# A change to a kernel

A Trainium2 kernel in raw Bass. Each change is traced through the code before it is run; then its result is given, and at the end why.

## The inputs

From the reference program:

~~~python
kernel_name = 'mk_perceiver_d1_seqx_r2_88ca54'
~~~

The reference program's inputs, by name, type and shape:

~~~text
x: float32 [8, 64, 512]
ctx_1024: float32 [8, 512, 512]
L0_xattn_w_cq: float32 [512]
L0_xattn_b_cq: float32 []
L0_xattn_w_c: float32 [512]
L0_xattn_b_c: float32 []
L0_xattn_w_q: float32 [512]
L0_xattn_b_q: float32 []
L0_xattn_W_l: float32 [512, 2048]
L0_xattn_b_l: float32 [512]
L0_attn_Wqkv_w: float32 [1536, 512]
L0_attn_Wqkv_b: float32 [1536]
L0_attn_conv_w: float32 [512, 512, 3]
L0_attn_conv_b: float32 [512]
L0_attn_out_w: float32 [512, 512]
L0_attn_out_b: float32 [512]
L0_ffn_gate_w: float32 [14, 512]
L0_ffn_w1: float32 [14, 512, 1024]
L0_ffn_b1: float32 [14, 1024]
L0_ffn_w2: float32 [14, 1024, 512]
L0_ffn_b2: float32 [14, 512]
~~~

## The kernel

This version passes the check below. Parts that the changes do not touch are left out, as marked.

~~~python
from contextlib import ExitStack
import concourse.bass as bass
from concourse import mybir
F32 = mybir.dt.float32
F32R = mybir.dt.float32r
I32 = mybir.dt.int32
U32 = mybir.dt.uint32
BF16 = mybir.dt.bfloat16
ALU = mybir.AluOpType
ACT = mybir.ActivationFunctionType
AX = mybir.AxisListType
P = 128
B, S = 8, 64
D = 512
# ... lines 15 to 17 left out
NT = N // P
H, DH = 16, 32
HR = P // DH
E, F = 14, 1024
# ... lines 22 to 35 left out
def perceiver_kernel(nc, t, out):
    ctx = ExitStack()
    with ctx:
# ... lines 39 to 49 left out
        ones_bf = sb("ones_bf", [P, P], BF16); before_bf = sb("before_bf", [P, P], BF16)
        before = sb("before", [P, P])
# ... lines 52 to 67 left out
        cn, cn_hi = overlaid("cn", "cn_hi", [P, NT, D])
# ... lines 69 to 136 left out
        top = sb("top", [P, NT, 8]); topi = sb("topi", [P, NT, 8], U32); topf = sb("topf", [P, NT, 2])
        wsum = sb("wsum", [P, NT]); wk = sb("wk", [P, NT, 2])
        oh = sb("oh", [P, 2, NT, E]); wsel = sb("wsel", [P, NT, E])
        wtmp = sb("wtmp", [P, NT, E]); wselT = sb("wselT", [ROWS3, NT, P], F32R)
        sel = sb("sel", [P, NT, E], BF16); sel_before = sb("sel_before", [P, NT, E], BF16)
        offset = sb("offset", [P, E]); beyond = sb("beyond", [P, E]); level = sb("level", [P, MORE])
        more = sb("more", [P, E, MORE]); made = sb("made", [P, E, MORE]); far = sb("far", [P, E])
        slot = sb("slot", [P, E])
        slot_c = sb("slot_c", [P, 2, E]); key = sb("key", [P, E, MORE]); base_slot = sb("base_slot", [P, 2])
        slot_k = sb("slot_k", [P, 2, NT]); slot_i = sb("slot_i", [P, 2, NT], I32)
        rank = sb("rank", [P, 2]); rel, inb, ww = (sb(v, [P, 2, 2, NT]) for v in ("rel", "inb", "ww")); lpos = sb("lpos", [P, 2, NT]); lw = sb("lw", [P, 2, NT]); wgot = sb("wgot", [P, 2, NT])
        G = 3 * FT // 4
        CH = G // 2
        c_hi_all = c_hi[:, :, :].rearrange("p k n -> p (k n)")
        w2_hi = [[A2r[:, 6144:7168], A2r[:, 7168:8192], wqkv_lo_flat[:, 4096:5120]],
                 [c_hi_all[:, 0:1024], c_hi_all[:, 1024:2048], wqkv_lo_flat[:, 5120:6144]]]
        h_hi = [v[:, 0:G * P].rearrange("p (f n) -> p f n", f=G) for v in (A2r[:, 1024:2048], att_r[:, :])]
        h_lo = A2r[:, 3072:5120].rearrange("p (u f n) -> p u f n", u=2, f=FT)[:, :, 0:G, :]
        c_hi_flat = c_hi[:, :, :].rearrange("p k n -> p (k n)")
        c_raw_flat = c_raw[:, :, :].rearrange("p k n -> p (k n)")
        ahead = [[wqkv_lo_flat[:, 0:F], wqkv_lo_flat[:, F:2 * F], A2r[:, 0:F], A2r[:, F:2 * F]],
                 [c_hi_flat[:, 0:F], c_hi_flat[:, F:2 * F],
                  w1_lo[:, 1, 2 * F:3 * F], w1_lo[:, 1, 3 * F:4 * F]]]
        ahead_raw = [[wqkv_flat[:, 0:F], wqkv_flat[:, F:2 * F], A2[:, 0:F], A2[:, F:2 * F]],
                     [c_raw_flat[:, 0:F], c_raw_flat[:, F:2 * F],
                      w1[:, 1, 2 * F:3 * F], w1[:, 1, 3 * F:4 * F]]]
        ahead_hi = [[wqkv_lo_flat[:, (2 + k) * F:(3 + k) * F] for k in range(KT)],
                    [w1_lo[:, 0, 0:F], w1_lo[:, 0, F:2 * F], w1_hi[:, 1, 2 * F:3 * F], w1_hi[:, 1, 3 * F:4 * F]]]
        wsel3 = att_f[:, 0:NT * ROWS3].rearrange("p (t e) -> p t e", t=NT)
        spread_rows = (attT[:, :, :], att[:, :].rearrange("p (t n) -> p t n", t=NT))
        slots_c = A2[:, 4096:4096 + 2 * (NT - 1) * E].rearrange("p (c t e) -> p c t e", c=2, t=NT - 1)
        bm, bv = (A2[:, at:at + OVER * E * MORE].rearrange("p (o i) -> p o i", o=OVER) for at in (6144, 6656))
        cnt = c2q[:, 3 * P:3 * P + NT * 2 * E].rearrange("p (t e) -> p t e", t=NT)
        blk_f = sb("blk_f", [P, 2, MAX_BLOCKS]); blk_i = sb("blk_i", [P, 2, MAX_BLOCKS], I32)
        steps = sb("steps", [P, 4])
        np_f = sb("np_f", [P, 4]); np_s = sb("np_s", [P, 2]); pairs_i = sb("pairs_i", [P, 2], I32)
        b1_sb = sb("b1_sb", [P, 2, FT])
        banks = ctx.enter_context(nc.psum_tensor("banks", [P, 8, 512], F32))
        pb = [banks[:, i, :] for i in range(8)]
        Z = pb[0:4]
# ... lines 177 to 183 stand in the diff
        x_in = [sem(f"x_in{n}") for n in range(NT)]
        qkv_high, qk_low, c_low = map(sem, ("qkv_high", "qk_low", "c_low"))
        wl_high, wl_low = sem("wl_high"), sem("wl_low")
        part_high = [sem(f"part_high{q}") for q in range(4)]; part_low = [sem(f"part_low{q}") for q in range(4)]
        conv_high, conv_low, pool_low, o_low = map(sem, ("conv_high", "conv_low", "pool_low", "o_low"))
        part_taken = sem("part_taken")
        q2c_taken, small_in = sem("q2c_taken"), sem("small_in")
        first_psum, zeros_ready = sem("first_psum"), sem("zeros_ready")
        wqkv_in, conv_in, wo_in, params_in = map(sem, ("wqkv_in", "conv_in", "wo_in", "params_in"))
        ctxT_in, ctxN_in = sem("ctxT_in"), sem("ctxN_in")
        wl_in = [sem(f"wl_in{i}") for i in range(4)]
        wl_first_in = [sem(f"wl_first_in{i}") for i in range(2)]
        w1_in, w2_in, b1_in = ([sem(f"{w}_in{u}") for u in range(2)] for w in ("w1", "w2", "b1"))
        consts, pool_step = sem("consts"), sem("pool_step")
        dve_step = sem("dve_step")
        normed, var_ready, root_ready = sem("normed"), sem("var_ready"), sem("root_ready")
        cT_psum, cT_ready, cw_ready = sem("cT_psum"), sem("cT_ready"), sem("cw_ready")
        s_psum, nmax_ready, exp_done, r_psum = map(sem, ("s_psum", "nmax_ready", "exp_done", "r_psum"))
        aT_psum, aT_ready, cq_psum, c2q_ready = map(sem, ("aT_psum", "aT_ready", "cq_psum", "c2q_ready"))
        c2qT_psum, c2qT_ready, cc_ready = map(sem, ("c2qT_psum", "c2qT_ready", "cc_ready"))
        m_ready, mT_psum, msub_ready, mexp_done = map(sem, ("m_ready", "mT_psum", "msub_ready", "mexp_done"))
        mn_ready, mn_psum, batt_ready, q2c_psum = map(sem, ("mn_ready", "mn_psum", "batt_ready", "q2c_psum"))
        cqT_ready, z_psum, pads_ready = sem("cqT_ready"), sem("z_psum"), sem("pads_ready")
        v_ready, fill_taken = sem("v_ready"), sem("fill_taken")
        filled = sem("filled")
        vx_in = [sem(f"vx_in{n}") for n in range(NT)]
        half_scored, sc_psum, sub_ready, pexp_done = map(sem, ("half_scored", "sc_psum", "sub_ready", "pexp_done"))
        hrec_ready, pr_ready, pT_psum, pT_ready = map(sem, ("hrec_ready", "pr_ready", "pT_psum", "pT_ready"))
        o_psum, o_ready, out_psum, out_taken = map(sem, ("o_psum", "o_ready", "out_psum", "out_taken"))
        lg_psum, lg_taken, lexp_done = map(sem, ("lg_psum", "lg_taken", "lexp_done"))
        top_ready = sem("top_ready")
        before_ready, last_psum, last_taken = sem("before_ready"), sem("last_psum"), sem("last_taken")
        count_taken = sem("count_taken")
        lastT_psum, last_ready, slot_row_made = sem("lastT_psum"), sem("last_ready"), sem("slot_row_made")
        sel_ready, count_psum, wsel_ready, wselT_psum = map(sem, ("sel_ready", "count_psum", "wsel_ready", "wselT_psum"))
        slots_ready, blocks_ready, scattered = map(sem, ("slots_ready", "blocks_ready", "scattered"))
        zero_made, rows_zeroed = sem("zero_made"), sem("rows_zeroed")
        gather_turn, spread_ready = sem("gather_turn"), sem("spread_ready")
        ahead_in = [sem(f"ahead_in{i}") for i in range(4)]
        next_in = [sem(f"next_in{u}") for u in range(2)]
        xg_in = [sem(f"xg_in{u}") for u in range(2)]
        hi_ready, lo_ready, xT_hi = sem("hi_ready"), sem("lo_ready"), sem("xT_hi")
        xT_psum, xT_ready, h_psum, hpre_ready = map(sem, ("xT_psum", "xT_ready", "h_psum", "hpre_ready"))
        hT_psum, gelu_done, y_psum = map(sem, ("hT_psum", "gelu_done", "y_psum"))
        y_taken = sem("y_taken")
        gelu_half, h_high, h_low = sem("gelu_half"), sem("h_high"), sem("h_low")
        w2_high, w2_low = sem("w2_high"), sem("w2_low")
        y_free = [sem(f"y_free{u}") for u in range(2)]
        y_gathered = [[sem(f"y_gathered{n}_{c}") for c in range(2)] for n in range(NT)]
        half_psum, half_taken = sem("half_psum"), sem("half_taken")
        clipped, out_stored = sem("clipped"), sem("out_stored")
        final_ready, final_last = sem("final_ready"), sem("final_last")
# ... lines 236 to 243 stand in the diff
        FILLS = BEFORE + [("v", 0), ("qk", 1, 0), ("qk", 1, 2), ("qk", 1, 4), ("qk", 1, 6),
                          ("v", 1), ("v", 2), ("v", 3)] + [
                              ("conv", p, k) for p in range(2) for k in range(KT)]
        def piece(*what):
            return FILLS.index(what)
        def conv_half(i):
            return CONV_ORDER[i // 2], slice(2 * (i % 2), 2 * (i % 2) + 2), slice(
                KT * CONV_ORDER[i // 2] + 2 * (i % 2), KT * CONV_ORDER[i // 2] + 2 * (i % 2) + 2)
        def pieces(part, n):
            return parts_ahead[:, n - 1] if part == 0 and n else parts[:, part]
        def source(part, n):
            return (cT[:, :, tile(n)], c2qT, ccT, cqT)[part]
        def sixth(i):
            return slice(D * i // 2, D * (i + 1) // 2)
        def sixth_hi(i):
            return qkv_hi[i // 2][:, :, D * (i % 2) // 2:D * (i % 2 + 1) // 2]
        def wl_half(i):
            at = KT * WL_ORDER[i // 2] + KT * (i % 2) // 2
            return slice(at, at + KT // 2)
        WL_ORDER = (0, 3, 1, 2)
        def pair_count(eng):
            eng.wait_ge(blocks_ready, 1)
            return eng.value_load(pairs_i[0:1, 0:1], min_val=E // 2, max_val=MAX_BLOCKS // 2)
        def expert_of(eng, b):
            return eng.value_load(blk_i[0:1, 0, bass.ds(b, 1)], min_val=0, max_val=E - 1)
        def rows_of(eng, b):
            return eng.value_load(blk_i[0:1, 1, bass.ds(b, 1)], min_val=0, max_val=ROW_BLOCKS - 1)
        @block.sync
        def _(sp):
            def load_x(n):
                sp.dma_start(x_res[:, n, :], t["x"][tile(n), :]).then_inc(x_in[n], 16)
            def load_ctxT(n):
                sp.wait_ge(s_psum, n)
                for j in range(2):
                    sp.dma_start(ctxT[:, j], t["ctxT"][2 * n + j]) \
                        .then_inc(ctxT_in, 16)
            def load_ctxN(n):
                if n:
                    sp.wait_ge(cq_psum, n)
                for j in range(2):
# ... lines 284 to 382 left out
        def _(act):
            act.dma_start(small[:, :], t["small"]).then_inc(small_in, 16)
            def copy_cT(l, n):
                act.wait_ge(cT_psum, NT * l + n + 1)
                nc.scalar.activation((c_hi if l == 1 else cT)[:, :, tile(n)], turn_bank(l, n)[:, :].rearrange(
                    "p (k n) -> p k n", k=KT), ACT.Copy).then_inc(cT_ready, 1)
            def widen_first():
                act.wait_ge(small_in, 16)
                act.wait_ge(cT_ready, 1)
# ... lines 392 to 397 left out
            def high_first():
                act.wait_ge(cT_psum, 1)
# ... lines 400 to 410 left out
            def high_part(part, n):
                if part == 0:
                    act.wait_ge(cT_ready, n + 1)
# ... lines 414 to 428 left out
            def turn_weights(n):
# ... lines 430 to 432 left out
                nc.scalar.activation(attT[:, :, :], TR[:, :].rearrange("p (k n) -> p k n", k=KT),
# ... lines 434 to 437 left out
            def copy_c2qT(n):
                act.wait_ge(c2qT_psum, n + 1)
                nc.scalar.activation(c2qT, TR[:, :].rearrange("p (k n) -> p k n", k=KT),
# ... lines 441 to 511 left out
            def exponentials(m):
                act.wait_ge(sub_ready, m + 1)
# ... lines 514 to 676 left out
        def _(pool):
# ... lines 678 to 693 left out
            nc.gpsimd.memset(ones_bf[:, :], 1.0).then_inc(consts, 1)
# ... lines 695 to 733 left out
            for n in range(NT):
                pool.wait_ge(slots_ready, n + 1)
                for c in range(2):
                    pool.indirect_dma_start(rows_dram, bass.IndirectOffsetOnAxis(ap=slot_i[:, c, n:n + 1], axis=0),
                                            cn[:, n, :], None).then_inc(scattered, 16)
# ... lines 739 to 761 left out
        def _(dve):
# ... lines 763 to 770 left out
            def norm_by_root(n):
                dve.wait_ge(root_ready, 2 + n)
                link(nc.vector.reciprocal(rstd[:, n:n + 1], sd[:, n:n + 1]))
                nc.vector.tensor_scalar(cn[:, n, :], x_res[:, n, :], mv[:, n, 0:1], rstd[:, n:n + 1],
                                        ALU.subtract, ALU.mult).then_inc(normed, 1)
            def norm(n):
# ... lines 777 to 787 left out
                nc.vector.tensor_scalar(cn[:, n, :], x_res[:, n, :], mv[:, n, 0:1], r,
# ... lines 789 to 803 left out
            def normalise(n):
                nc.vector.tensor_scalar(cn[:, n, :], x_res[:, n, :], mv[:, n, 0:1], rstd[:, n:n + 1],
# ... lines 806 to 810 left out
            def widen(n):
                dve.wait_ge(cT_ready, n + 1)
# ... lines 813 to 845 left out
            def norm_sums(n):
# ... lines 847 to 849 left out
                nc.vector.tensor_scalar(c2q[:, :], CQ[:, :], arec[:, n:n + 1], None, ALU.mult) \
# ... lines 851 to 876 left out
            def add_z(n):
                dve.wait_ge(z_psum, n + 1)
                link(nc.vector.tensor_tensor(x_res[:, n, :], Z[n][:, :], x_res[:, n, :], ALU.add))
                norm(n)
            def low_c(n):
                dve.wait_ge(cT_ready, NT + n + 1)
# ... lines 883 to 895 left out
            dve.wait_ge(cT_ready, 1)
# ... lines 897 to 972 left out
            def softmax(m):
# ... lines 974 to 979 left out
                nc.vector.tensor_tensor(sco[:, u], scores, hmax[:, :].unsqueeze(2).to_broadcast([P, H, S]),
                                        ALU.subtract).then_inc(sub_ready, 1)
# ... lines 982 to 987 left out
            def take_out(m):
                n = m % NT
                dve.wait_ge(o_psum, 2 * m + 2)
                for w in range(2):
# ... lines 992 to 997 left out
                    nc.vector.tensor_tensor(dst, src, bias, ALU.add).then_inc(o_ready, 1)
                if m >= NT:
                    return
                for w in range(2):
                    dve.wait_ge(o_ready, 2 * m + w + 1)
                    for hp in range(2):
                        k, b = w + 2 * hp, 2 * (n % 2)
                        at = 2 * P * w + P * hp
                        nc.vector.scalar_tensor_tensor(
                            o_lo[n // 2][:, k, b:b + 2, 1:S + 1],
                            out_bank(w)[:, at:at + P].rearrange("p (b s) -> p b s", b=2),
                            qkv_b[:, 2 * KT + k:2 * KT + k + 1],
                            o_hi[:, k, 2 * n:2 * n + 2, 1:S + 1].bitcast(F32), ALU.add, ALU.subtract).then_inc(o_low, 1)
            def low_conv(i):
                dve.wait_ge(conv_high, i + 1)
                tap, ks, tiles = conv_half(i)
                nc.vector.tensor_tensor(conv_lo[:, tiles, :], conv[:, tiles, :], conv_hi[tap][:, ks, :].bitcast(F32),
                                        ALU.subtract).then_inc(conv_low, 1)
            def add_out_bias(n):
                dve.wait_ge(normed, 2 * NT)
                link(nc.vector.tensor_tensor(x_res[:, n, :], x_res[:, n, :], ob_row[:, :], ALU.add))
            def finish(n):
                dve.wait_ge(out_psum, n + 1)
                nc.vector.tensor_tensor(x_res[:, n, :], pb[(len(FILLS) + n) % 2][:, :], x_res[:, n, :], ALU.add) \
                    .then_inc(out_taken, 1)
                dve.wait_ge(out_taken, n + 1)
            every = expert_row[:, :]
            def take_logits(n):
                dve.wait_ge(lg_psum, n + 1)
                nc.vector.tensor_copy(lgc[:, n, :], LG).then_inc(lg_taken, 1)
            def choose(n):
                dve.wait_ge(lg_taken, n + 1)
                link(nc.vector.max(top[:, n, :], lgc[:, n, :]))
                link(nc.vector.max_index(topi[:, n, :], top[:, n, :], lgc[:, n, :]))
                link(nc.vector.tensor_copy(topf[:, n, :], topi[:, n, 0:2]))
                link(nc.vector.tensor_tensor(oh[:, :, n, :], every.unsqueeze(1).to_broadcast([P, 2, E]),
                                             topf[:, n, :].unsqueeze(2).to_broadcast([P, 2, E]), ALU.is_equal))
                nc.vector.tensor_tensor(sel[:, n, :], oh[:, 0, n, :], oh[:, 1, n, :], ALU.add).then_inc(sel_ready, 1)
            def after_choice(n):
                nc.vector.tensor_scalar(lneg[:, n:n + 1], top[:, n, 0:1], -1.0, None, ALU.mult).then_inc(top_ready, 1)
                if n + 1 < NT:
                    dve.wait_ge(sel_ready, n + 1)
                    if n == 0:
                        ins = nc.vector.tensor_copy(sel_before[:, 1, :], sel[:, 0, :])
                    else:
                        ins = nc.vector.tensor_tensor(sel_before[:, n + 1, :], sel_before[:, n, :], sel[:, n, :],
                                                      ALU.add)
                    ins.then_inc(before_ready, 1)
# ... lines 1046 to 1052 stand in the diff
                                                    ALU.add, ALU.mult))
                for e in range(2):
                    nc.vector.tensor_scalar(spread_rows[e][:, n, :], slot_row[:, :], rank[:, e:e + 1], None,
                                            ALU.is_equal).then_inc(spread_ready, 1)
                dve.wait_ge(spread_ready, 2 * n + 2)
            def place(n):
                pos = cnt[:, n, 0:E]
                link(nc.vector.scalar_tensor_tensor(far[:, :], pos, float(P), beyond[:, :], ALU.is_ge, ALU.mult))
                link(nc.vector.tensor_tensor(slot[:, :], pos, offset[:, :], ALU.add))
                link(nc.vector.tensor_tensor(slot[:, :], slot[:, :], far[:, :], ALU.add))
                link(nc.vector.tensor_tensor(slot_c[:, :, :], oh[:, :, n, :],
                                             slot[:, :].unsqueeze(1).to_broadcast([P, 2, E]), ALU.mult))
                link(nc.vector.tensor_reduce(slot_k[:, :, n], slot_c[:, :, :], AX.X, ALU.add))
                nc.vector.tensor_copy(slot_i[:, :, n], slot_k[:, :, n]).then_inc(slots_ready, 1)
            def place_rest():
                rest = slice(1, NT)
                pos = cnt[:, rest, 0:E]
                a, b = (v[:, :, :].rearrange("p e q -> p (e q)").rearrange("p (t e) -> p t e", e=E)
                        for v in (made, more))
                per = (P, NT - 1, E)
                link(nc.vector.scalar_tensor_tensor(a, pos, float(P), beyond[:, :].unsqueeze(1).to_broadcast(per),
                                                    ALU.is_ge, ALU.mult))
                link(nc.vector.tensor_tensor(b, pos, offset[:, :].unsqueeze(1).to_broadcast(per), ALU.add))
                link(nc.vector.tensor_tensor(b, b, a, ALU.add))
                link(nc.vector.tensor_tensor(slots_c, oh[:, :, rest, :],
                                             b.unsqueeze(1).to_broadcast([P, 2, NT - 1, E]), ALU.mult))
                link(nc.vector.tensor_reduce(slot_k[:, :, rest], slots_c, AX.X, ALU.add))
                nc.vector.tensor_copy(slot_i[:, :, rest], slot_k[:, :, rest]).then_inc(slots_ready, NT - 1)
            def list_blocks():
                upto = cnt[:, NT - 1, E:2 * E]
                link(nc.vector.tensor_tensor(more[:, :, :], upto.unsqueeze(2).to_broadcast([P, E, MORE]),
                                             level[:, :].unsqueeze(1).to_broadcast([P, E, MORE]), ALU.is_gt))
                flat = [v[:, :, :].rearrange("p e q -> p (e q)") for v in (made, more, key)] + [over_e, over_r]
                link(nc.vector.tensor_tensor_scan(flat[0], ones[:, :], flat[1], 0.0, ALU.mult, ALU.add))
                for c in range(4):
                    link(nc.vector.tensor_scalar(np_f[:, c:c + 1], made[:, E - 1, MORE - 1:MORE], 2.0 * c, None,
                                                 ALU.is_gt))
                link(nc.vector.tensor_reduce(np_s[:, 0:1], np_f[:, :], AX.X, ALU.add))
                link(nc.vector.tensor_scalar(np_s[:, 1:2], np_s[:, 0:1], float(E // 2 - 1), None, ALU.add))
                link(nc.vector.tensor_scalar(np_s[:, 0:1], np_s[:, 0:1], float(E // 2), None, ALU.add))
                link(nc.vector.tensor_copy(pairs_i[:, :], np_s[:, :]))
# ... lines 1094 to 1164 left out
            sums(2)
            take_out(1)
            softmax(3)
            sums(3)
            for n in range(NT):
                add_out_bias(n)
            dve.wait_ge(slot_row_made, 3)
            link(nc.vector.tensor_copy(slot_row[:, :], slot_row_i))
            link(nc.vector.tensor_copy(over_e, over_e_i))
            link(nc.vector.tensor_copy(over_r, over_r_i))
            take_out(2)
            split_lo_ahead(0, range(2))
            take_out(3)
            softmax(4)
            split_lo_ahead(0, range(2, 3))
            sums(4)
            softmax(5)
            sums(5)
            take_out(4)
            softmax(6)
            split_lo_ahead(0, range(3, KT))
            sums(6)
            finish(0)
            take_out(5)
            norm(0)
            softmax(7)
            finish(1)
            take_out(6)
            sums(7)
            take_logits(0)
            variance(1)
            choose(0)
            after_choice(0)
            norm_by_root(1)
            finish(2)
            take_counts(0)
            variance(2)
            spread(0)
            take_out(7)
            take_logits(1)
# ... lines 1205 to 1219 stand in the diff
            choose(3)
            take_counts(3)
            spread(3)
            take_xT(0, 0)
            after_choice(3)
            place_rest()
            take_xT(1, 1)
            split_lo_ahead(1, range(1))
            split_lo_ahead(1, range(1, KT))
            def take_h(b, u):
                dve.wait_ge(h_psum, b + 1)
                if not isinstance(b, int) or b:
                    dve.wait_ge(hT_psum, b)
                for c in range(2):
                    nc.vector.tensor_copy(hpre[:, c * 512:(c + 1) * 512], HP[u][c][:, :]).then_inc(hpre_ready, 1)
            def routing_shares():
                dve.wait_ge(lexp_done, 2 * NT)
                link(nc.vector.reciprocal(lsum[:, :], lsum[:, :]))
                link(nc.vector.tensor_tensor(top2[:, :, :], top2[:, :, :], lsum[:, :].unsqueeze(2)
                                             .to_broadcast([P, NT, 2]), ALU.mult))
                link(nc.vector.tensor_reduce(wsum[:, :], top2[:, :, :], AX.X, ALU.add))
                link(nc.vector.tensor_scalar(wsum[:, :], wsum[:, :], 1e-10, None, ALU.max))
                link(nc.vector.reciprocal(wsum[:, :], wsum[:, :]))
                link(nc.vector.tensor_tensor(wk[:, :, :], top2[:, :, :], wsum[:, :].unsqueeze(2)
                                             .to_broadcast([P, NT, 2]), ALU.mult))
                link(nc.vector.tensor_tensor(wtmp[:, :, :], oh[:, 0], wk[:, :, 0:1].to_broadcast([P, NT, E]), ALU.mult))
                link(nc.vector.tensor_tensor(wsel[:, :, :], oh[:, 1], wk[:, :, 1:2].to_broadcast([P, NT, E]), ALU.mult))
                link(nc.vector.memset(wsel3, 0.0))
                for at in (0, 32, 64):
                    ins = nc.vector.tensor_tensor(wsel3[:, :, at:at + E], wsel[:, :, :], wtmp[:, :, :], ALU.add)
                    if at < 64:
                        link(ins)
                ins.then_inc(wsel_ready, 1)
            def low_w2(b, u):
                for i in range(CH):
                    dve.wait_ge(w2_high, CH * b + i + 1)
                    at = slice(2 * i * D, 2 * (i + 1) * D)
                    nc.vector.tensor_tensor(w2_lo[:, u, at], w2[:, u, at], w2_hi[u][i].bitcast(F32), ALU.subtract) \
                        .then_inc(w2_low, 1)
            def low_h(b, u):
# ... lines 1260 to 1309 left out
            def add_gathered(n, c):
                dve.wait_ge(y_gathered[n][c], 16)
                link(nc.vector.scalar_tensor_tensor(cn[:, n, :], got[:, n, c, :], wgot[:, c, n:n + 1],
                                                    cn[:, n, :], ALU.mult, ALU.add))
            def close(n):
                y = got[:, n, 0, :]
                dve.wait_ge(last_psum, n + 1)
                link(nc.vector.tensor_tensor(y, pb[n][:, :], cn[:, n, :], ALU.add))
# ... lines 1318 to 1328 left out
        def _(pe):
            mm = nc.tensor.matmul
            def transposes(bank, src):
                for k in range(KT):
                    ins = nc.tensor.transpose(bank[:, tile(k)], src[:, tile(k)], ident[:, :])
                return ins
            def turn_normed(l, n):
                pe.wait_ge(normed, NT * l + n + 1)
                transposes(turn_bank(l, n), cn[:, n, :]).then_inc(cT_psum, 1)
# ... lines 1338 to 1347 left out
            def project(n, part, ks=range(KT)):
                pe.wait_ge(part_high[part], n + 1)
                high, low = pieces(part, n)[:, 0], pieces(part, n)[:, 1]
                if n == 0 and part == 0:
                    pe.wait_ge(wl_low, 1)
                    for k in range(2):
                        mm(Z[0][:, :], high[:, k, :], wl_hi[:, k, :], start=(k == 0), stop=False)
                        mm(Z[0][:, :], high[:, k, :], wl_lo[:, k, :], start=False, stop=False)
                    pe.wait_ge(wl_high, 2)
                    for k in range(2, KT):
                        mm(Z[0][:, :], high[:, k, :], wl_hi[:, k, :], start=False, stop=False)
                    pe.wait_ge(wl_low, 2)
                    for k in range(2, KT):
                        mm(Z[0][:, :], high[:, k, :], wl_lo[:, k, :], start=False, stop=False)
                for k in ks if n or part else ():
# ... lines 1363 to 1365 left out
                    mm(Z[n][:, :], high[:, k, :], wl_hi[:, at, :], start=(part == 0 and k == 0), stop=False)
                    mm(Z[n][:, :], high[:, k, :], wl_lo[:, at, :], start=False, stop=False)
                pe.wait_ge(part_low[part], n + 1)
                for k in ks:
                    ins = mm(Z[n][:, :], low[:, k, :], wl_hi[:, KT * part + k, :], start=False,
# ... lines 1371 to 1382 left out
            def turn_weights(n):
# ... lines 1384 to 1386 left out
                transposes(TR, att[:, :]).then_inc(aT_psum, 1)
                pe.wait_ge(m_ready, n + 1)
                nc.tensor.transpose(MI[0:1, P:2 * P], msum[:, n:n + 1], ident[:, :]).then_inc(mT_psum, 1)
            def attend(n):
# ... lines 1391 to 1394 left out
                else:
                    pe.wait_ge(cT_ready, 2)
                for k in range(KT):
                    for j in range(2):
                        ins = mm(CQ[S * j:S * (j + 1), :], attT[:, k, S * j:S * (j + 1)], ctxN[:, j, k, :],
# ... lines 1400 to 1405 left out
            def batch_sums(n):
                pe.wait_ge(batt_ready, 2 * n + 2)
                for k in range(KT):
                    ins = mm(MI[:, Q2C + 2 * k:Q2C + 2 * k + 2], cn[:, n, tile(k)], batt[:, n, :],
                             start=True, stop=True)
                ins.then_inc(q2c_psum, 1)
            def turn_c2q(n):
                pe.wait_ge(c2q_ready, n + 1)
                transposes(TR, c2q[:, :]).then_inc(c2qT_psum, 1)
            pe.wait_ge(zeros_ready, 1)
            for _ in range(12):
                mm(Z[1][:, :], zero_bf[:, :], zero_bf[:, :].unsqueeze(1).to_broadcast([P, KT, P]), start=True, stop=True)
# ... lines 1418 to 1453 left out
            def fill_conv(slot, g, bank, parts):
# ... lines 1455 to 1457 left out
                if 0 in parts:
                    pe.wait_ge(o_ready, 4 * n + 4)
# ... lines 1460 to 1476 left out
            def fill(*slot, parts=(0, 1)):
# ... lines 1478 to 1485 left out
                if what == "qk":
                    pe.wait_ge(cT_ready, NT + 2 * n + 2)
# ... lines 1488 to 1504 left out
                        mm(bank[:, :], c_hi[:, k, tile(n)], v_hi[:, k, :], start=(k == 0), stop=False)
                        mm(bank[:, :], c_lo[:, k, tile(n)], v_hi[:, k, :], start=False, stop=False)
                    pe.wait_ge(pool_low, 2)
                    for k in range(KT):
                        ins = mm(bank[:, :], c_hi[:, k, tile(n)], wqkv_lo[:, k, 2 * D:3 * D], start=False,
                                 stop=(k == KT - 1))
                ins.then_inc(filled, 1)
            def scores(m, half):
                n = m % NT
                if half == 0:
                    if m:
                        pe.wait_ge(sub_ready, m)
                    if m >= NT:
                        last = ("conv", n // 2, KT - 1)
                    else:
                        last = BEFORE[-1] if n < 2 else ("qk", 1, 6)
                    pe.wait_ge(fill_taken, piece(*last) + 1)
                    for b in range(2):
                        mm(PS[:, b, :], ident_bf[:, :], causal_bf[:, :, :].rearrange("p h k -> p (h k)"),
                           start=True, stop=False, skip_group_check=True)
                else:
                    pe.wait_ge(half_scored, m + 1)
                for c in range(KT):
                    for b in range(2):
                        r = 2 * half + b
                        for j in range(2):
                            rows = slice(DH * r, DH * (r + 1))
                            cols = slice(n * P + S * j, n * P + S * (j + 1))
                            at = 2 * P * half + S * c
                            ins = mm(PS[S * j:S * (j + 1), b, at:at + S], qT[rows, c, cols],
                                     kT[rows, c, cols], start=False, stop=True, skip_group_check=True)
                ins.then_inc(sc_psum if half else half_scored, 1)
            def values(m):
                pe.wait_ge(pr_ready, m + 1)
                if m:
                    pe.wait_ge(pT_ready, 2 * m)
                for g in range(2 * HR):
                    ins = nc.tensor.transpose(PT[g // 4][:, tile(g % 4)],
                                              prb[:, m % 2, 2 * g:2 * g + 2, :].rearrange("p h k -> p (h k)"),
                                              ident[:, :])
                ins.then_inc(pT_psum, 1)
# ... lines 1546 to 1553 stand in the diff
                if m < NT:
                    pe.wait_ge(vx_in[n], 32)
                for hp in range(2):
                    for j in range(2):
                        for r in range(HR):
                            for w in range(2):
                                h = HR * (2 * hp + w) + r
                                v = vN if w == j else vX
                                at = 2 * P * w + P * hp + S * j
                                ins = mm(out_bank(w)[DH * r:DH * (r + 1), at:at + S],
                                         v[S * w:S * (w + 1), n, DH * h:DH * (h + 1)],
                                         prT[S * w:S * (w + 1), u, 4 * (r % 2) + 2 * (r // 2) + hp, S * j:S * (j + 1)],
                                         start=True, stop=True)
                ins.then_inc(o_psum, 2)
            def out_project(n, half):
                g = len(FILLS) + n
                if half == 0:
                    if n >= 2:
                        pe.wait_ge(out_taken, n - 1)
                    else:
                        pe.wait_ge(fill_taken, g - 1)
                    pe.wait_ge(o_ready, 2 * (NT + n) + 2)
                    if n == 0:
                        pe.wait_ge(wo_in, 16)
                for k in range(half * KT // 2, (half + 1) * KT // 2):
                    ins = mm(FB[g % 2][:, :], cT[:, k, tile(n)], wo[:, k, :], start=(k == 0), stop=(k == KT - 1))
                if half:
                    ins.then_inc(out_psum, 1)
            def turn_gate(n):
# ... lines 1583 to 1595 stand in the diff
            def counts(n):
# ... lines 1597 to 1609 stand in the diff
            project(NT - 1, 3)
            turn_normed(1, NT - 2)
            project(NT - 1, 2).then_inc(z_psum, 1)
            fill(*BEFORE[1])
            fill(*BEFORE[2])
            fill(*BEFORE[3])
            turn_normed(1, NT - 1)
            fill("v", 0)
            scores(0, 0)
            fill("qk", 1, 0)
            scores(0, 1)
            fill("qk", 1, 2)
            scores(1, 0)
            fill("qk", 1, 4)
            scores(1, 1)
            fill("qk", 1, 6)
            values(0)
            fill("v", 1)
            outputs(0)
            scores(2, 0)
            fill("v", 2)
            scores(2, 1)
            values(1)
            fill("v", 3)
            outputs(1)
            scores(3, 0)
            scores(3, 1)
            fill("conv", 0, 0)
            values(2)
            fill("conv", 0, 1)
            outputs(2)
            fill("conv", 0, 2)
            values(3)
            fill("conv", 0, 3)
            outputs(3)
            def dispatch(n, e):
                pe.wait_ge(spread_ready, 2 * n + e + 1)
                if n == 0 and e == 0:
                    pe.wait_ge(pT_ready, 4 * NT)
                    for i in range(2):
                        mm(XF[i][:, :], zero_bf[:, :], causal_bf[:, :, :].rearrange("p h k -> p (h k)"),
                           start=True, stop=False, skip_group_check=True)
                for k in range(KT):
                    ins = mm(XF[e][:, tile(k)], cn[:, n, tile(k)], spread_rows[e][:, n, :],
                             start=False, stop=(n == NT - 1), skip_group_check=True)
                if n == NT - 1:
                    ins.then_inc(xT_psum, 1)
            scores(4, 0)
            fill("conv", 1, 0, parts=(0,))
            scores(4, 1)
            fill("conv", 1, 0, parts=(1,))
            fill("conv", 1, 1)
            scores(5, 0)
            fill("conv", 1, 2)
            scores(5, 1)
            values(4)
            fill("conv", 1, 3)
            outputs(4)
            scores(6, 0)
            scores(6, 1)
            values(5)
            out_project(0, 0)
            out_project(0, 1)
            outputs(5)
            scores(7, 0)
            out_project(1, 0)
            scores(7, 1)
            values(6)
            turn_gate(0)
            out_project(1, 1)
            outputs(6)
            gate_logits(0)
            out_project(2, 0)
            out_project(2, 1)
            values(7)
            turn_gate(1)
            counts(0)
            outputs(7)
            gate_logits(1)
            out_project(3, 0)
            out_project(3, 1)
            turn_gate(2)
# ... lines 1692 to 1707 stand in the diff
                pe.wait_ge(xT_ready, b)
                transposes(XT, xg[:, u, :]).then_inc(xT_psum, 1)
            def hidden(b, u, order=range(KT), done=0):
                pe.wait_ge(xT_ready, b + 1)
                if not isinstance(b, int) or b >= 2:
                    pe.wait_ge(hpre_ready, 2 * b - 2)
                first = isinstance(b, int) and b < 2
                for i, k in enumerate(order):
                    i += done
                    pe.wait_ge(lo_ready, KT * b + i + 1)
                    part = slice(k * F, (k + 1) * F)
                    high = ahead_hi[b][k] if first else w1_hi[:, u, part]
                    low = ahead[b][k] if first else w1_lo[:, u, part]
                    for c in range(2):
                        at = slice(c * 512, (c + 1) * 512)
                        mm(HP[u][c][:, :], xr[:, 0, u, k, :], high[:, at], start=(i == 0), stop=False)
                        mm(HP[u][c][:, :], xr[:, 0, u, k, :], low[:, at], start=False, stop=False)
                        ins = mm(HP[u][c][:, :], xr[:, 1, u, k, :], high[:, at], start=False,
                                 stop=(i == KT - 1))
                if done + len(order) == KT:
                    ins.then_inc(h_psum, 1)
                return ins
            def turn_hidden(b):
                pe.wait_ge(hpre_ready, 2 * b + 2)
                if not isinstance(b, int) or b:
                    pe.wait_ge(gelu_done, b)
                for f in range(FT):
                    ins = nc.tensor.transpose(HT[f // 4][:, tile(f % 4)], hpre[:, tile(f)], ident[:, :])
                ins.then_inc(hT_psum, 1)
            def output(b, u, loaded, between=None):
                pe.wait_ge(gelu_done, b + 1)
                pe.wait_ge(w2_in[u], loaded)
                if not isinstance(b, int) or b:
                    pe.wait_ge(y_taken, b + 1)
                if isinstance(b, int):
                    for f in range(FT):
                        if between and f == FT // 2:
                            between()
                        ins = mm(YP[:, :], hT[:, u, f, :], w2[:, u, f * D:(f + 1) * D],
                                 start=(f == 0), stop=(f == FT - 1))
# ... lines 1748 to 1750 left out
            def split_output(onto, b, u, at, width, between=None):
# ... lines 1752 to 1756 left out
                for f in range(G):
# ... lines 1758 to 1760 left out
                    own = slice(f % 2 * D + at, f % 2 * D + at + width)
                    mm(onto, h_hi[u][:, f, :], w2_hi[u][f // 2][:, own], start=False, stop=False)
                    mm(onto, h_hi[u][:, f, :], w2_lo[:, u, cols], start=False, stop=False)
                    ins = mm(onto, h_lo[:, u, f, :], w2_hi[u][f // 2][:, own], start=False, stop=(f == G - 1))
# ... lines 1765 to 1781 left out
            pe.wait_ge(count_taken, NT)
# ... lines 1783 to 1816 left out
            for n in range(NT):
                mm(pb[n][:, :], wselT[:, n, :], b2_r[:, :], start=True, stop=False, skip_group_check=True)
# ... lines 1819 to 1829 left out
            for n in range(NT):
                mm(pb[n][:, :], last_wT[:, 0, n, :], ysb[:, 0, :], start=False, stop=False, skip_group_check=True)
                for c in range(2):
# ... lines 1833 to 1835 left out
                    ins = mm(pb[n][:, half], last_wT[:, 1, n, :], ysb[:, 1, half], start=False, stop=True,
# ... lines 1837 to 1876 left out
~~~

## The check

Each version is built for the chip and then run in the instruction-level simulator with its race detector on. The run must end, and the outputs must be finite and agree with the reference within bounds. A version can fail by a data race, a semaphore race, a deadlock, NaN or inf, wrong values, a read of memory that it has not written, or a refusal by the build. The simulator fills memory that was never written with NaN and refuses most reads of bytes that still belong to an earlier tile.

## Change 1, to the kernel above

~~~diff
--- before.py
+++ after.py
@@ -177,7 +177,7 @@
         SC, TR, CQ, MI = pb[4:8]
         FB, PT, TB, PS, PO = pb[0:2], pb[2:4], pb[4], banks[:, 5:7, :], pb[7]
         LG = pb[6][:, 0:E]
-        CNT = pb[5]
+        CNT = [pb[6][:, 32:32 + 2 * E]] + [pb[7][:, 0:2 * E]] * (NT - 1)
         HALF = (pb[4][:, 0:D // 2], pb[5][:, 0:D // 2])
         HP, HT, XT, YP = (pb[0:2], pb[2:4]), pb[4:6], pb[6], pb[7]
         XF = pb[2:4]
@@ -236,8 +236,10 @@
         block = ctx.enter_context(nc.Block())
         def tile(n):
             return slice(n * P, (n + 1) * P)
+        def gate_bank(n):
+            return pb[5] if n else TB
         def turn_bank(l, n):
-            return TB if l == 2 else Z[n] if l == 1 or n >= 2 else (TR, CQ)[n]
+            return gate_bank(n) if l == 2 else Z[n] if l == 1 or n >= 2 else (TR, CQ)[n]
         def out_bank(w):
             return TB if w else PO
         BEFORE = [("qk", 0, f) for f in range(0, 2 * KT, 2)]
@@ -1046,7 +1048,7 @@
                     dve.wait_ge(before_ready, n + 1)
             def take_counts(n):
                 dve.wait_ge(count_psum, n + 1)
-                nc.vector.tensor_copy(cnt[:, n, :], CNT[:, 0:2 * E]).then_inc(count_taken, 1)
+                nc.vector.tensor_copy(cnt[:, n, :], CNT[n]).then_inc(count_taken, 1)
                 dve.wait_ge(count_taken, n + 1)
             def spread(n):
                 link(nc.vector.scalar_tensor_tensor(rank[:, :], cnt[:, n, 0:2], 1.0, sel[:, n, 0:2],
@@ -1205,15 +1207,15 @@
             choose(1)
             norm_by_root(2)
             after_choice(1)
+            place(0)
             finish(3)
             variance(3)
             take_counts(1)
+            spread(1)
             norm_by_root(3)
-            place(0)
             take_logits(2)
             choose(2)
             after_choice(2)
-            spread(1)
             take_counts(2)
             spread(2)
             take_logits(3)
@@ -1546,8 +1548,8 @@
             def outputs(m):
                 n, u = m % NT, m % 2
                 pe.wait_ge(pT_ready, 2 * m + 2)
-                if m >= 2 * NT - 2:
-                    pe.wait_ge(cT_ready, m + 3)
+                if m == 2 * NT - 2:
+                    pe.wait_ge(cT_ready, 2 * NT + 1)
                 if m:
                     pe.wait_ge(o_ready, 2 * m)
                     pe.wait_ge(o_low, 4 * min(m, NT))
@@ -1583,13 +1585,16 @@
                 pe.wait_ge(normed, 2 * NT + n + 1)
                 if n:
                     pe.wait_ge(cT_ready, 2 * NT + n)
-                pe.wait_ge(o_ready, 2 * (NT + min(n + 2, NT)))
-                transposes(TB, cn[:, n, :]).then_inc(cT_psum, 1)
+                    pe.wait_ge(sub_ready, 2 * NT)
+                else:
+                    pe.wait_ge(o_ready, 2 * (NT + 2))
+                transposes(gate_bank(n), cn[:, n, :]).then_inc(cT_psum, 1)
             def gate_logits(n):
                 pe.wait_ge(cT_ready, 2 * NT + n + 1)
                 pe.wait_ge(sub_ready, 2 * NT)
                 if n:
                     pe.wait_ge(lg_taken, n)
+                    pe.wait_ge(count_taken, 1)
                 for k in range(KT):
                     ins = mm(LG, cT[:, k, tile(n)], gate[:, k, :], start=(k == 0), stop=(k == KT - 1))
                 ins.then_inc(lg_psum, 1)
@@ -1597,13 +1602,14 @@
                 pe.wait_ge(sel_ready, n + 1)
                 pe.wait_ge(sub_ready, 2 * NT)
                 if n:
+                    pe.wait_ge(o_ready, 4 * NT)
                     pe.wait_ge(before_ready, n)
                     pe.wait_ge(count_taken, n)
                 for i, own in enumerate((before_bf, ones_bf)):
                     at = i * E
                     if n:
-                        mm(CNT[:, at:at + E], ones_bf[:, :], sel_before[:, n, :], start=True, stop=False)
-                    ins = mm(CNT[:, at:at + E], own[:, :], sel[:, n, :], start=(n == 0), stop=True)
+                        mm(CNT[n][:, at:at + E], ones_bf[:, :], sel_before[:, n, :], start=True, stop=False)
+                    ins = mm(CNT[n][:, at:at + E], own[:, :], sel[:, n, :], start=(n == 0), stop=True)
                 ins.then_inc(count_psum, 1)
             fill(*BEFORE[0])
             project(NT - 1, 1)
@@ -1692,16 +1698,16 @@
             counts(1)
             dispatch(0, 0)
             gate_logits(2)
+            dispatch(0, 1)
             turn_gate(3)
-            dispatch(0, 1)
             counts(2)
+            dispatch(1, 0)
             gate_logits(3)
-            dispatch(1, 0)
             dispatch(1, 1)
+            dispatch(2, 0)
             counts(3)
-            dispatch(2, 0)
+            dispatch(2, 1)
             dispatch(3, 0)
-            dispatch(2, 1)
             dispatch(3, 1)
             def turn_x(b, u, loaded):
                 pe.wait_ge(xg_in[u], loaded)
~~~

### Trace

1. The diff in order.
 - `CNT` becomes a list: entry 0 is bank 6 columns 32 to 59 (E = 14), entries 1 to 3 are bank 7 columns 0 to 27. It was bank 5.
 - `gate_bank(n)` is bank 4 (`TB`) for n = 0 and bank 5 otherwise; `turn_bank(2, n)` follows it.
 - `take_counts` reads `CNT[n]`.
 - VectorE order: `place(0)` moves ahead of `finish(3)`; `spread(1)` moves ahead of `norm_by_root(3)`.
 - `outputs` keeps a `cT_ready` wait only at m = 6, value 9.
 - `turn_gate` swaps its `o_ready` wait for `sub_ready` 8 when n > 0, and keeps `o_ready` 12 for n = 0.
 - `gate_logits` gains `count_taken` 1 for n > 0.
 - `counts` gains `o_ready` 16 for n > 0 and writes `CNT[n]`.
 - The TensorE tail interleaves `dispatch`, `turn_gate(3)`, `counts` and `gate_logits` differently.

2. Operands. NT is 4, so `CNT` has four entries. `CNT[n]` is [128, 28], and `cnt[:, n, :]` is 2E = 28 wide. The matmul slices `CNT[n][:, at:at + E]` take columns 0 to 13 and 14 to 27, in fp32 and inside one bank. VectorE reads PSUM at a 4-byte aligned start (32 columns = 128 bytes). The [P, 512] transpose target fits bank 5. Any use of `CNT` in left-out lines cannot be seen; every printed use is converted.

3. Bank 4. `turn_gate(0)` writes `TB` after `o_ready` 12, meaning `take_out(5)` is done, since each `take_out` adds 2. `outputs(6)` then writes `out_bank(1)` = `TB`; does it overwrite a transpose not yet copied? It waits `cT_ready` 9, the ACT copy of tile 0 (4 + 4 + 1). `outputs(7)` lost its wait for 10, but tile 1's transpose now lies in bank 5, and `o_ready` 14 covers `take_out(6)`. Bank 4 holds no gate transpose after tile 0.

4. Bank 5. It was half of `PS`. `turn_gate(1)` waits `sub_ready` 8, raised by the subtraction of `softmax(7)`, which uses `hmax` and so comes after the maximum over the same scores. `turn_gate(2)` waits `cT_ready` 10 and `turn_gate(3)` waits 11, so each earlier ACT copy has left the bank. The ACT copy goes through `turn_bank(l, n)`, and so reads the same bank that TensorE writes. The later use of bank 5 as `HT` comes behind `gate_logits(3)`, which waits `cT_ready` 12 on the same queue.

5. Bank 6, the riskiest sharing: logits and tile 0's counts. The Trainium skill's PSUM page says two engines on one bank and quadrant collide even at disjoint columns, so columns 0 to 13 against 32 to 59 give no protection.
 - `counts(0)` waits `sel_ready` 1; `choose(0)` waits `lg_taken` 1 first, so `take_logits(0)` has finished reading.
 - `gate_logits(1)` waits `lg_taken` 1 and the new `count_taken` 1, so `take_counts(0)` has finished.
 - `gate_logits(2)` waits `lg_taken` 2, `gate_logits(3)` waits 3. No later count touches bank 6.
 - Could a `start=True` damage data? The PSUM page says it clears bits over the bank, not data, and no group is open there: every logits group and both count groups have stopped.

6. Bank 7. `counts(1)` follows `outputs(7)` in the TensorE queue. Does it meet `take_out(7)` reading `PO`? The new `o_ready` 16 is reached only after both additions of `take_out(7)`. `counts(2)` waits `count_taken` 2 and `counts(3)` waits 3, so the previous copy is out. Within `counts(1)`, the first half is start then accumulate and stop, then the second half likewise; clearing bits at the second start harms no open sum.

7. Bank 7 later becomes `YP`. Its last reader is now `take_counts(3)`. VectorE waits `count_taken` 4 inside it before `spread(3)`, and `dispatch(3, 1)` waits `spread_ready` 8. Every later TensorE write to bank 7 is therefore behind that read, besides the printed `pe.wait_ge(count_taken, NT)`.

8. Is there a cycle? The TensorE tail against VectorE:
 - `turn_gate(1)` needs `normed` 10; `norm_by_root(1)` comes after `choose(0)`, fed by `gate_logits(0)`, already issued.
 - `counts(0)`, then `outputs(7)` need `sel_ready` 1, `o_ready` 14: met.
 - `gate_logits(1)` needs `count_taken` 1; `take_counts(0)` stands behind `finish(2)`, fed by `out_project(2)` issued earlier.
 - `out_project(3)` needs `o_ready` 16, from `take_out(7)`, which precedes `take_logits(1)`.
 - `turn_gate(2)` needs `normed` 11, after `choose(1)`: fed.
 - `counts(1)` needs `sel_ready` 2, `before_ready` 1: both earlier. VectorE then passes `finish(3)`, `take_counts(1)`, `spread(1)`, `norm_by_root(3)`.
 - `gate_logits(2)` needs `cT_ready` 11. `turn_gate(3)` needs `normed` 12, available without logits 2.
 - `counts(2)` needs `sel_ready` 3, fed by `gate_logits(2)`. `dispatch(1, 0)` needs `spread_ready` 3.
 - `gate_logits(3)` and `dispatch(1, 1)` follow; `dispatch(2, 0)` needs 5, from `spread(2)` after `take_counts(2)`.
 - `counts(3)` needs `sel_ready` 4, from `choose(3)` after `spread(2)`; `dispatch(2, 1)` needs 6, and `dispatch(3, *)` need 7 and 8, from `spread(3)` after `take_counts(3)`.
 The chain advances at each point. ACT's own order is left out; its visible suppliers and consumers keep their relative tile order.

9. Dispatch order. Do the sums in `XF[0]` and `XF[1]` still close properly? Each e takes n = 0, 1, 2, 3; the zeroing is under `n == 0 and e == 0`, still first; `xT_psum` goes up for e = 0 then e = 1. Unchanged meaning.

10. `place(0)` earlier. It reads `cnt[:, 0, 0:E]`, taken with a wait in `take_counts(0)`; `oh[:, :, 0, :]`, linked in `choose(0)`; and `offset`, `beyond`, whose makers are left out. The instructions it jumped wait on `out_psum`, `root_ready` and `count_psum`, none of which supplies constants. `slots_ready` still rises 1 then 3; Pool's first scatter uses `slot_i[:, c, 0:1]`, disjoint from the later `rest` write. The scatter reads `cn[:, 0, :]`, complete since its transpose fed logits 0.

11. `spread(1)` earlier. `rank` is reused, but `spread(0)` ends with a wait for `spread_ready` 2. `cnt[:, 1]` is waited in `take_counts(1)`, and rows for tile 1 are separate from tile 0's rows that TensorE reads. Values do not change.

12. Weighing: no printed line leaves an access open. The riskiest new access is `gate_logits(1)` writing bank 6 near `take_counts(0)`, closed by `pe.wait_ge(count_taken, 1)`; next is `counts(1)` on bank 7, closed by `o_ready` 16. The remaining doubt is in left-out ACT order and constants. The forecast is a pass.

Verdict before the run: it passes the check (chance of passing: 88 in 100).

### Result

The version passed the check. It also gave the right result on a Trainium2 chip.

## Why change 1 passed

A near version failed with a data race:

~~~text
PsumBankConflict: PSUM bank conflict (core 0): PE WRITE(banks) and the earlier DVE READ(banks) both use PSUM bank 6, partitions 0-31, and nothing orders them: the earlier instruction is DVE instruction #300 and engine PE is only synchronized with DVE instructions through #298.
Prior Instruction I-1636 : DVE TensorCopy wait:S[count_psum]>=1 out=[dt.float32@c2q_set+384:[[512, 128], [1, 28]]] in=[dt.float32@banks_set+3104:[[4096, 128], [1, 28]]]  update:S[count_taken]++1
[cut]
~~~

From that version to this one:

~~~diff
--- before.py
+++ after.py
@@ -178,5 +178,5 @@
         FB, PT, TB, PS, PO = pb[0:2], pb[2:4], pb[4], banks[:, 5:7, :], pb[7]
         LG = pb[6][:, 0:E]
-        CNT = pb[6][:, 32:32 + 2 * E]
+        CNT = [pb[6][:, 32:32 + 2 * E]] + [pb[7][:, 0:2 * E]] * (NT - 1)
         HALF = (pb[4][:, 0:D // 2], pb[5][:, 0:D // 2])
         HP, HT, XT, YP = (pb[0:2], pb[2:4]), pb[4:6], pb[6], pb[7]
@@ -1049,5 +1049,5 @@
             def take_counts(n):
                 dve.wait_ge(count_psum, n + 1)
-                nc.vector.tensor_copy(cnt[:, n, :], CNT).then_inc(count_taken, 1)
+                nc.vector.tensor_copy(cnt[:, n, :], CNT[n]).then_inc(count_taken, 1)
                 dve.wait_ge(count_taken, n + 1)
             def spread(n):
@@ -1595,4 +1595,5 @@
                 if n:
                     pe.wait_ge(lg_taken, n)
+                    pe.wait_ge(count_taken, 1)
                 for k in range(KT):
                     ins = mm(LG, cT[:, k, tile(n)], gate[:, k, :], start=(k == 0), stop=(k == KT - 1))
@@ -1602,4 +1603,5 @@
                 pe.wait_ge(sub_ready, 2 * NT)
                 if n:
+                    pe.wait_ge(o_ready, 4 * NT)
                     pe.wait_ge(before_ready, n)
                     pe.wait_ge(count_taken, n)
@@ -1607,6 +1609,6 @@
                     at = i * E
                     if n:
-                        mm(CNT[:, at:at + E], ones_bf[:, :], sel_before[:, n, :], start=True, stop=False)
-                    ins = mm(CNT[:, at:at + E], own[:, :], sel[:, n, :], start=(n == 0), stop=True)
+                        mm(CNT[n][:, at:at + E], ones_bf[:, :], sel_before[:, n, :], start=True, stop=False)
+                    ins = mm(CNT[n][:, at:at + E], own[:, :], sel[:, n, :], start=(n == 0), stop=True)
                 ins.then_inc(count_psum, 1)
             fill(*BEFORE[0])
~~~

The weak place is bank 6, shared by the logits, `LG = pb[6][:, 0:E]`, and tile 0's counts in columns 32 to 59. The Trainium skill's PSUM page states the rule: two engines may not use one bank and quadrant at once, and disjoint columns do not help. The message enforces the same rule.

TensorE issues `counts(0)`, `outputs(7)`, `gate_logits(1)`. In the near version `gate_logits(1)` waited on `lg_taken` 1, which VectorE raises before `take_counts(0)`. Nothing held TensorE behind that copy.

The message names the copy: it waits `count_psum` 1, its input offset is 3104 = 6·512 + 32, and its output +384 is `cnt[:, 0, :]`. The TensorE write is cut from the message, but the printed order leaves only `gate_logits(1)`: nothing else writes bank 6 between `counts(0)` and `counts(1)`, and `counts(1)` waits for `count_taken` 1. `pe.wait_ge(count_taken, 1)` closes that pair.

In the near version every tile's counts stood in bank 6, so `gate_logits(2)` against `take_counts(1)` would have been open too (not run). Moving tiles 1 to 3 to bank 7 removes that pairing. There `pe.wait_ge(o_ready, 4 * NT)`, 16, holds `counts(1)` until `take_out(7)` has read `PO`, and `count_taken` orders the later counts. In the kernel before the change, counts had bank 5 and logits bank 6, so this pair never met.

The trace in hindsight. Step 5 decided it: it set aside the disjoint columns and found `count_taken` 1 between `take_counts(0)` and `gate_logits(1)`, the protection the near version lacked. Step 6 closed the bank 7 side with `o_ready` 16. Recounted values agree: `cT_ready` 9 and 12, `normed` 10 to 12, `spread_ready` 1 to 8. 

Steps 4 and 8 leaned on left-out lines of `softmax` and of ACT's order, and step 10 on unprinted makers of `offset` and `beyond`. The pass settles those doubts for the simulator's check, and the correct chip run agrees.

To carry over. When a change puts two small PSUM results in one bank and quadrant, check that each TensorE write to that bank and quadrant waits for VectorE's last read of either result; a wait on one result's copy does not cover a later copy of the other, and disjoint columns give no protection.
